# Hidden-activation transpose moved from TensorE and ScalarE to a DMA transpose, with the rounding offset removed inside the down projection

A Trainium2 kernel in raw Bass, reviewed for correctness before it was run.

## The reference

~~~python
import numpy as np
import jax
import jax.numpy as jnp
def _softmax(x, axis=-1):
    return jax.nn.softmax(x, axis=axis)
def _gelu(x):
    return jax.nn.gelu(x, approximate=True)
def _silu(x):
    return jax.nn.silu(x)
def _sigmoid(x):
    return jax.nn.sigmoid(x)
def _layernorm(x, axis=-1, eps=1e-05):
    m = jnp.mean(x, axis=axis, keepdims=True)
    v = jnp.var(x, axis=axis, keepdims=True)
    return (x - m) / jnp.sqrt(v + eps)
def _scatter_add(tgt, idx, src, axis=0):
    return tgt.at[idx].add(src)
def _segment_sum(src, seg, n):
    return jax.ops.segment_sum(src, seg, n)
kernel_name = 'mk_flamingo_gated_d1_seqx_r4_b8c6f4'
def setup_inputs(seed: int=0):
    np.random.seed(seed)
    _w = jnp.asarray
    def _rec_inputs():
        import jax
        import jax.numpy as jnp
        _rk = jax.random.key(seed)
        x = -0.0002928 + 1 * jax.random.normal(jax.random.fold_in(_rk, 1), (128, 128, 256), jnp.float32)
        _lenS = 128 - jax.random.randint(jax.random.fold_in(_rk, 7), (128,), 0, max(1, 128 // 4) + 1, jnp.int32)
        _lenS2 = 128 - jax.random.randint(jax.random.fold_in(_rk, 8), (128,), 0, max(1, 128 // 4) + 1, jnp.int32)
        _ctx_1024P = jax.random.normal(jax.random.fold_in(_rk, 11), (128, 16, 256), jnp.float32)
        _ctx_1024c = jax.random.dirichlet(jax.random.fold_in(_rk, 511), 0.3 * jnp.ones((16,), jnp.float32), (128, 128))
        _ctx_1024t = jnp.einsum('bsk,bkd->bsd', _ctx_1024c, _ctx_1024P)
        _ctx_1024t = _ctx_1024t * jax.lax.rsqrt(jnp.mean(jnp.square(_ctx_1024t)) + 1e-12) * 0.953939
        ctx_1024 = -1.39393e-06 + 0.999914 * (_ctx_1024t + 0.3 * jax.random.normal(jax.random.fold_in(_rk, 611), (128, 128, 256), jnp.float32))
        _g = jax.random.normal(jax.random.fold_in(_rk, 9001), (2, 1), jnp.float32)
        _g = jnp.sign(_g) * jnp.maximum(jnp.abs(_g), 1.0) + (_g == 0) * 1.0
        g_xattn = _g[0]
        g_ffn = _g[1]
        return (x, ctx_1024, g_xattn, g_ffn)
    x, ctx_1024, g_xattn, g_ffn = _rec_inputs()
    def _L0_xattn_setup():
        import jax, jax.numpy as jnp
        import numpy as np
        B, T, D_MODEL, N_HEAD = (1, 1024, 256, 16)
        HEAD_DIM = D_MODEL // N_HEAD
        IS_CAUSAL = True
        def _mha(querys, keys, values, Wq, bq, Wk, bk, Wv, bv, Wo, bo):
            b, t, c = querys.shape
            q = (querys @ Wq.T + bq).reshape(b, t, N_HEAD, HEAD_DIM).transpose(0, 2, 1, 3)
            k = (keys @ Wk.T + bk).reshape(b, t, N_HEAD, HEAD_DIM).transpose(0, 2, 1, 3)
            v = (values @ Wv.T + bv).reshape(b, t, N_HEAD, HEAD_DIM).transpose(0, 2, 1, 3)
            scores = jnp.einsum('bhqd,bhkd->bhqk', q, k) / jnp.sqrt(jnp.float32(HEAD_DIM))
            if IS_CAUSAL:
                causal = jnp.tril(jnp.ones((t, t), dtype=bool))
                scores = jnp.where(causal, scores, jnp.float32(-jnp.inf))
            weights = jax.nn.softmax(scores, axis=-1)
            attn = jnp.einsum('bhqk,bhkd->bhqd', weights, v)
            out = attn.transpose(0, 2, 1, 3).reshape(b, t, c)
            return out @ Wo.T + bo
        key = jax.random.key(seed)
        ks = jax.random.split(key, 11)
        s_in = 1.0 / np.sqrt(D_MODEL)
        return {'querys': jax.random.normal(ks[0], (B, T, D_MODEL), dtype=jnp.float32), 'keys': jax.random.normal(ks[1], (B, T, D_MODEL), dtype=jnp.float32), 'values': jax.random.normal(ks[2], (B, T, D_MODEL), dtype=jnp.float32), 'Wq': jax.random.normal(ks[3], (D_MODEL, D_MODEL), dtype=jnp.float32) * s_in, 'bq': jnp.zeros((D_MODEL,), dtype=jnp.float32), 'Wk': jax.random.normal(ks[4], (D_MODEL, D_MODEL), dtype=jnp.float32) * s_in, 'bk': jnp.zeros((D_MODEL,), dtype=jnp.float32), 'Wv': jax.random.normal(ks[5], (D_MODEL, D_MODEL), dtype=jnp.float32) * s_in, 'bv': jnpp_zeros() if False else jnp.zeros((D_MODEL,), dtype=jnp.float32), 'Wo': jax.random.normal(ks[6], (D_MODEL, D_MODEL), dtype=jnp.float32) * s_in, 'bo': jnp.zeros((D_MODEL,), dtype=jnp.float32)}
    _L0_xattn_all = _L0_xattn_setup()
    _L0_xattn_in = {k: v for k, v in _L0_xattn_all.items() if k in ('Wq', 'bq', 'Wk', 'bk', 'Wv', 'bv', 'Wo', 'bo')}
    del _L0_xattn_all
    def _L0_ffn_setup():
        import jax, jax.numpy as jnp
        import numpy as np
        HIDDEN = 256
        INNER = 1024
        def _weight_quant(w):
            scale = 1.0 / jnp.clip(jnp.mean(jnp.abs(w)), 1e-05)
            wq = jnp.clip(jnp.round(w * scale), -1.0, 1.0) / scale
            return w + jax.lax.stop_gradient(wq - w)
        def _act_quant(x):
            scale = 127.0 / jnp.clip(jnp.max(jnp.abs(x), axis=-1, keepdims=True), 1e-05)
            xq = jnp.clip(jnp.round(x * scale), -128.0, 127.0) / scale
            return x + jax.lax.stop_gradient(xq - x)
        def _bitlinear(x, w):
            return jnp.einsum('bsi,oi->bso', _act_quant(x), _weight_quant(w))
        key = jax.random.key(seed)
        k0, k1, k2, k3 = jax.random.split(key, 4)
        x = jax.random.normal(k0, (4, 512, HIDDEN), dtype=jnp.float32)
        w_gate = jax.random.normal(k1, (INNER, HIDDEN), dtype=jnp.float32) / np.sqrt(HIDDEN)
        w_up = jax.random.normal(k2, (INNER, HIDDEN), dtype=jnp.float32) / np.sqrt(HIDDEN)
        w_down = jax.random.normal(k3, (HIDDEN, INNER), dtype=jnp.float32) / np.sqrt(INNER)
        return {'x': x, 'w_gate': w_gate, 'w_up': w_up, 'w_down': w_down}
    _L0_ffn_all = _L0_ffn_setup()
    _L0_ffn_in = {k: v for k, v in _L0_ffn_all.items() if k in ('w_gate', 'w_up', 'w_down')}
    del _L0_ffn_all
    return {'x': x, 'ctx_1024': ctx_1024, 'g_xattn': g_xattn, 'g_ffn': g_ffn, 'L0_xattn_Wq': _L0_xattn_in['Wq'], 'L0_xattn_bq': _L0_xattn_in['bq'], 'L0_xattn_Wk': _L0_xattn_in['Wk'], 'L0_xattn_bk': _L0_xattn_in['bk'], 'L0_xattn_Wv': _L0_xattn_in['Wv'], 'L0_xattn_bv': _L0_xattn_in['bv'], 'L0_xattn_Wo': _L0_xattn_in['Wo'], 'L0_xattn_bo': _L0_xattn_in['bo'], 'L0_ffn_w_gate': _L0_ffn_in['w_gate'], 'L0_ffn_w_up': _L0_ffn_in['w_up'], 'L0_ffn_w_down': _L0_ffn_in['w_down']}
def reference(x, ctx_1024, g_xattn, g_ffn, L0_xattn_Wq, L0_xattn_bq, L0_xattn_Wk, L0_xattn_bk, L0_xattn_Wv, L0_xattn_bv, L0_xattn_Wo, L0_xattn_bo, L0_ffn_w_gate, L0_ffn_w_up, L0_ffn_w_down):
    import jax
    import jax.numpy as jnp
    def _L0_xattn_ref(querys, keys, values, Wq, bq, Wk, bk, Wv, bv, Wo, bo):
        import jax, jax.numpy as jnp
        import numpy as np
        B, T, D_MODEL, N_HEAD = (1, 1024, 256, 16)
        HEAD_DIM = D_MODEL // N_HEAD
        IS_CAUSAL = True
        def _mha(querys, keys, values, Wq, bq, Wk, bk, Wv, bv, Wo, bo):
            b, t, c = querys.shape
            q = (querys @ Wq.T + bq).reshape(b, t, N_HEAD, HEAD_DIM).transpose(0, 2, 1, 3)
            k = (keys @ Wk.T + bk).reshape(b, t, N_HEAD, HEAD_DIM).transpose(0, 2, 1, 3)
            v = (values @ Wv.T + bv).reshape(b, t, N_HEAD, HEAD_DIM).transpose(0, 2, 1, 3)
            scores = jnp.einsum('bhqd,bhkd->bhqk', q, k) / jnp.sqrt(jnp.float32(HEAD_DIM))
            if IS_CAUSAL:
                causal = jnp.tril(jnp.ones((t, t), dtype=bool))
                scores = jnp.where(causal, scores, jnp.float32(-jnp.inf))
            weights = jax.nn.softmax(scores, axis=-1)
            attn = jnp.einsum('bhqk,bhkd->bhqd', weights, v)
            out = attn.transpose(0, 2, 1, 3).reshape(b, t, c)
            return out @ Wo.T + bo
        return _mha(querys, keys, values, Wq, bq, Wk, bk, Wv, bv, Wo, bo)
    def _L0_ffn_ref(x, w_gate, w_up, w_down):
        import jax, jax.numpy as jnp
        import numpy as np
        HIDDEN = 256
        INNER = 1024
        def _weight_quant(w):
            scale = 1.0 / jnp.clip(jnp.mean(jnp.abs(w)), 1e-05)
            wq = jnp.clip(jnp.round(w * scale), -1.0, 1.0) / scale
            return w + jax.lax.stop_gradient(wq - w)
        def _act_quant(x):
            scale = 127.0 / jnp.clip(jnp.max(jnp.abs(x), axis=-1, keepdims=True), 1e-05)
            xq = jnp.clip(jnp.round(x * scale), -128.0, 127.0) / scale
            return x + jax.lax.stop_gradient(xq - x)
        def _bitlinear(x, w):
            return jnp.einsum('bsi,oi->bso', _act_quant(x), _weight_quant(w))
        gate = jax.nn.silu(_bitlinear(x, w_gate))
        up = _bitlinear(x, w_up)
        return _bitlinear(gate * up, w_down)
    x = x + jnp.tanh(g_xattn[0]) * _L0_xattn_ref(_layernorm(x, axis=-1), ctx_1024, ctx_1024, L0_xattn_Wq, L0_xattn_bq, L0_xattn_Wk, L0_xattn_bk, L0_xattn_Wv, L0_xattn_bv, L0_xattn_Wo, L0_xattn_bo)
    x = x + jnp.tanh(g_ffn[0]) * _L0_ffn_ref(_layernorm(x, axis=-1), L0_ffn_w_gate, L0_ffn_w_up, L0_ffn_w_down)
    return x
_drawn_inputs = setup_inputs
def setup_inputs(seed=0):
    import zlib
    import numpy as np
    out = dict(_drawn_inputs(seed))
    spreads = {'L0_xattn_bq': (0.0, 0.426),
     'L0_xattn_bk': (0.0, 0.8),
     'L0_xattn_bv': (0.0, 0.1),
     'L0_xattn_bo': (0.0, 0.1)}
    factors = {}
    for name, (base, spread) in spreads.items():
        noise = np.random.default_rng([zlib.crc32(name.encode()), seed]).standard_normal(out[name].shape)
        drawn = base * np.exp(spread * noise) if base else spread * noise
        out[name] = jnp.asarray(drawn.astype(out[name].dtype))
    for name, factor in factors.items():
        out[name] = (out[name] * factor).astype(out[name].dtype)
    return out
~~~

## The kernel before

This version passed the check below.

Parts that the change does not touch are left out, as marked.

~~~python
import concourse.bass as bass
from concourse import mybir
from contextlib import ExitStack
F32 = mybir.dt.float32
F32R = mybir.dt.float32r
F16 = mybir.dt.float16
BF16 = mybir.dt.bfloat16
ALU = mybir.AluOpType
ACT = mybir.ActivationFunctionType
AX = mybir.AxisListType
P = 128
BANK = 512
HI, LO = 0, 1
TERMS = ((HI, HI), (LO, HI), (HI, LO))
LN_EPS = 1e-5
QUANT_MIN = 1e-5
QMAX = 127.0
ROUND16 = 1536.0
ROUND32 = 12582912.0
MASKED = -1e30
def flamingo_block(nc, x, ctx_in, g_x, g_f, wq, bq, wk, bk, wv, bv, wo, bo, w_gate, w_up, w_down, out):
    N_SEQ, T, D = x.shape
    INNER = w_gate.shape[0]
    HEADS, HD = 16, D // 16
    DC = D // P
    IC = INNER // P
    HPC = P // HD
    VW = 32
    HALF = INNER // 2
    HALF_P = P // 2
    halves = (slice(0, HALF_P), slice(HALF_P, P))
    PAIRS = N_SEQ // 2
    assert T == P and DC == 2 and HALF == BANK and PAIRS > 6
    SCALE = float(HD) ** -0.5
    es = ExitStack()
    with es:
        def sb(name, shape, dt=F32):
            return es.enter_context(nc.sbuf_tensor(name, shape, dt))
        def sem(name):
            return es.enter_context(nc.semaphore(name))
        psum = es.enter_context(nc.psum_tensor("psum", [P, 8 * BANK], F32))
        def bank(b, n=1):
            return psum[:, b * BANK:(b + n) * BANK]
        ident = sb("ident", [P, P])
# ... lines 45 to 93 left out
        xc = sb("xc", [P, D])
        xq = sb("xq", [P, D], F16)
        xq_t = sb("xq_t", [P, DC, P], F16)
        th = sb("th", [P, 2, HALF])
        gu = sb("gu", [P, 2, HALF])
        h = sb("h", [P, 2, HALF])
        hq = sb("hq", [P, INNER], F16)
        h_t = sb("h_t", [P, INNER], F16)
        y = sb("y", [P, 2, D])
        st1 = sb("st1", [P, 2, 6])
        mv1 = sb("mv1", [P, 2, 2])
        ln1 = sb("ln1", [P, 2, 3])
        st2 = sb("st2", [P, 6])
        mv2 = sb("mv2", [P, 2])
# ... lines 108 to 112 left out
        X_V = x.rearrange("(n s) t d -> n t s d", s=2)
        C_V = ctx_in.rearrange("(n s) t d -> n t s d", s=2)
# ... lines 115 to 127 left out
        dset = sem("dset")
        abs_done = sem("abs_done")
        abs_mm = sem("abs_mm")
        g_rnd, tern = sem("g_rnd"), sem("tern")
        g_tr = sem("g_tr")
        g_ev = sem("g_ev")
        with nc.Block() as block:
            @block.sync
            def _(sp):
                for n, w in enumerate((wq, wk, wv, wo)):
                    sp.dma_start(w_nat[:, n], w.rearrange("(c p) i -> p c i", p=P)).then_inc(w_in[n], 16)
                for n, w in enumerate((w_gate, w_up)):
                    sp.dma_start(g_nat[:, n, :].rearrange("p (c i) -> p c i", i=D),
                                 w.rearrange("(c p) i -> p c i", p=P)).then_inc(g_in[n], 16)
                sp.dma_start(g_nat[:, 2, :].rearrange("p (c i) -> p c i", i=INNER),
                             w_down.rearrange("(c p) i -> p c i", p=P)).then_inc(g_in[2], 16)
                sp.dma_start(c_in[:, :, :], C_V[0]).then_inc(c_ld, 32)
                sp.dma_start(x_in[:, :, :], X_V[0]).then_inc(x_ld, 32)
            @block.scalar
            def _(act):
                for n, g in enumerate((g_x, g_f)):
                    act.dma_start(gates[:, n:n + 1], g.rearrange("(a d) -> a d", a=1).to_broadcast((P, 1))).then_inc(gates_in, 16)
                with nc.allow_non_contiguous_dma(reason="a few hundred bias values"):
                    for dst, src in ((bq_c, bq), (bk_c, bk), (bv_c, bv)):
                        act.dma_start(dst[:, :], src.rearrange("(c p) -> p c", p=P)).then_inc(b_in, 16)
# ... lines 153 to 171 left out
                for n in range(3):
                    act.wait_ge(g_rnd, n + 1)
                    nc.scalar.activation(g_tern[:, n, :], g_nat[:, n, :], ACT.Copy, bias=-ROUND32).then_inc(tern, 1)
            @block.gpsimd
            def _(pool):
                nc.gpsimd.memset(ones[:, :], 1.0).then_inc(made, 1)
                pool.wait_ge(made, 1)
                nc.gpsimd.affine_select(out=ident[:, :], in_=ones[:, :], compare_op=ALU.is_equal, fill=0.0, base=0,
                                        pattern=[[1, P]], channel_multiplier=-1).then_inc(made, 1)
                pool.wait_ge(made, 2)
                nc.gpsimd.tensor_copy(ident16[:, :], ident[:, :]).then_inc(made, 1)
                nc.gpsimd.memset(minus_half[:, :], -0.5)
                nc.gpsimd.memset(zeros[:, :], 0.0).then_inc(zeroed, 1)
                pool.wait_ge(zeroed, 1)
                def select(n, src, op, fill, base, step):
                    return nc.gpsimd.affine_select(out=piece[:, n, :], in_=src, compare_op=op, fill=fill, base=base,
                                                   pattern=[[step, P]], channel_multiplier=-step)
                select(SEL_DOWN, ones[:, :], ALU.is_equal, 0.0, HALF_P, 1)
                select(SEL_UP, ones[:, :], ALU.is_equal, 0.0, -HALF_P, 1)
# ... lines 191 to 195 left out
                select(UPTO_UP, piece[:, PAST_0, :], ALU.is_ge, 0.0, HALF_P, -1).then_inc(pieces, 1)
                nc.gpsimd.memset(k_blk[:, :, :, :, :, :].bitcast(F32), 0.0).then_inc(pieces, 1)
                nc.gpsimd.memset(v_sb[:, :, :, HD:VW], 0.0).then_inc(vz, 1)
                pool.wait_ge(vz, 1)
                nc.gpsimd.memset(v_sb[:, :, :, HD:HD + 1], 1.0).then_inc(vz, 1)
                pool.wait_ge(vz, 2)
                pool.wait_ge(pieces, 3)
                for part, which in ((HI, PAST_UP), (LO, UPTO_UP)):
                    for c in range(DC):
                        nc.gpsimd.tensor_copy(k_blk[halves[0], part, c, :, 4:8, :],
                                              piece[halves[0], which, :].unsqueeze(1).unsqueeze(1).to_broadcast((HALF_P, 2, 4, P)))
            @block.tensor
            def _(pe):
                pe.wait_ge(made, 3)
# ... lines 210 to 216 left out
                pe.wait_ge(abs_done, 3)
                nc.tensor.matmul(bank(5)[:, 0:3], ones[:, :], wabs[:, :], start=True, stop=True).then_inc(abs_mm, 1)
                pe.wait_ge(bvb_done, 1)
                pe.wait_ge(wof_done, 1)
                for ic in range(DC):
                    last = nc.tensor.matmul(bank(4)[:, 0:D], bv_b[:, ic, :], wo_f[:, ic, :], start=ic == 0, stop=ic == DC - 1)
                last.then_inc(bo_mm, 1)
                for n in range(3):
# ... lines 225 to 228 left out
                    b0 = (6, 0, 2)[n]
                    dst = bank(b0, 2).bitcast(F16)
                    for k in range(IC):
                        for c in range(DC):
                            if n < 2:
                                src, at = g_tern[:, n, k * D + c * P:k * D + (c + 1) * P], c * INNER + k * P
                            else:
                                src, at = g_tern[:, n, c * INNER + k * P:c * INNER + (k + 1) * P], k * D + c * P
                            last = nc.tensor.transpose(dst[:, at:at + P], src, ident16[:, :])
                    last.then_inc(g_tr, 1)
            @block.vector
            def _(dve):
                steps = [0]
                def link(ins):
                    steps[0] += 1
                    ins.then_inc(dset, 1)
                    dve.wait_ge(dset, steps[0])
                def sum_abs(n):
                    dve.wait_ge(g_in[n], 16)
                    nc.vector.tensor_reduce(out=wabs[:, n:n + 1], in_=g_nat[:, n, :], axis=AX.X, op=ALU.add,
                                            apply_absolute_value=True).then_inc(abs_done, 1)
                def low_part(n):
                    dve.wait_ge(w_hi, n + 1)
                    lo, hi = (w_t[n][:, part].rearrange("p c o -> p (c o)") for part in (LO, HI))
                    nc.vector.scalar_tensor_tensor(out=lo, in0=bank(n), scalar=(SCALE, 1.0, 1.0, tgates[:, 0:1])[n],
                                                   in1=hi.bitcast(F32), op0=ALU.mult, op1=ALU.subtract).then_inc(w_lo, 1)
                sum_abs(0)
# ... lines 256 to 259 left out
                low_part(3)
                nc.vector.tensor_scalar(wo_f[:, :, :].rearrange("p c o -> p (c o)"), bank(3), tgates[:, 0:1], None,
                                        ALU.mult).then_inc(wof_done, 1)
                dve.wait_ge(b_in, 4 * 16)
                nc.vector.tensor_copy(bv_b[:, :, :], bv_c[:, :].unsqueeze(2).to_broadcast((P, DC, P))).then_inc(bvb_done, 1)
                sum_abs(2)
                dve.wait_ge(abs_mm, 1)
                link(nc.vector.tensor_scalar(wmean[:, :], bank(5)[:, 0:3], 1.0 / (INNER * D), QUANT_MIN, ALU.mult, ALU.max))
                link(nc.vector.reciprocal(wscale[:, :], wmean[:, :]))
                link(nc.vector.tensor_scalar(cst[:, 0:1], wmean[:, 0:1], 0.5 / QMAX, None, ALU.mult))
# ... lines 270 to 277 left out
                nc.vector.scalar_tensor_tensor(out=bo_eff[:, :], in0=bo_b[:, :], scalar=tgates[:, 0:1],
                                               in1=bank(4)[:, 0:D], op0=ALU.mult, op1=ALU.add)
                for n, dst in enumerate((wg_t, wu_t, wd_t)):
                    dve.wait_ge(g_tr, n + 1)
                    nc.vector.tensor_copy(dst[:, :, :].rearrange("p a b -> p (a b)"),
                                          bank((6, 0, 2)[n], 2).bitcast(F16)).then_inc(g_ev, 1)
                dve.wait_ge(g_ev, 3)
        kb_ld = sem("kb_ld")
        y_st = [sem("y_st0"), sem("y_st1")]
        ctx_cp, k_cp, xn_cp, q_cp = sem("ctx_cp"), sem("k_cp"), sem("xn_cp"), sem("q_cp")
        res_ok = sem("res_ok")
        ctx_tr, ctx_hi, ctx_lo = sem("ctx_tr"), sem("ctx_hi"), sem("ctx_lo")
        ln1_st = sem("ln1_st")
        ln1_ag = sem("ln1_ag")
# ... lines 292 to 314 left out
        th_ok = [sem("th_ok0"), sem("th_ok1")]
        gu_ok = [sem("gu_ok0"), sem("gu_ok1")]
        h_ok = [sem("h_ok0"), sem("h_ok1")]
        gs_ok = sem("gs_ok")
        h_own_ok, h_max_ok, h_scale_ok, h_rcp_ok, h_factor_ok, y_factor_ok = (
            sem(n) for n in ("h_own", "h_row_max", "h_row_scale", "h_row_rcp", "h_row_factor", "y_factor"))
        hq_ok, h_tr, ht_ok = sem("hq_ok"), sem("h_tr"), sem("ht_ok")
        dn_mm, y_ok = sem("dn_mm"), sem("y_ok")
        S_B = [bank(0, 2), bank(2, 2)]
        GATE, UP = bank(4), bank(5)
        DOWN = bank(7)[:, 0:D]
        XQ16 = bank(4).bitcast(F16)
        T16 = bank(5).bitcast(F16)
        IN_T, B6, B7 = bank(4), bank(6), bank(7)
        OT_PS, XO_PS = bank(6)[:, 0:D], bank(7)[:, D:2 * D]
        def wait(eng, s, value):
            if not isinstance(value, int) or value > 0:
                eng.wait_ge(s, value)
        held = sem("held")
        def hold(eng):
            eng.sem_inc(held, 1)
        class Section:
            def __init__(self, even, s, proj=True, attn=True, outp=True, ffn=True, down=True, more=True, ahead=0):
                self.even, self.s, self.ahead = even, s, ahead
                self.proj, self.attn, self.outp, self.ffn, self.down, self.more = proj, attn, outp, ffn, down, more
            def tile(self, back):
                return self.even + (self.ahead + self.s + 1 - back)
            def pair(self, back):
                return self.even + (4 - 2 * back)
        def sections(even):
            n = even if isinstance(even, int) else None
            got = []
            for s in range(2):
                t = None if n is None else n + s
                got.append(Section(
                    even, s,
                    proj=n is None or n // 2 + 1 < PAIRS,
                    attn=t is None or 0 <= t < N_SEQ,
# ... lines 353 to 369 left out
        with nc.Block() as block:
            @block.sync
            def _(sp):
                def load_x(c):
                    wait(sp, xn_ok, c.pair(0))
                    hold(sp)
                    wait(sp, xb_ok, c.pair(0))
                    hold(sp)
                    sp.dma_start(x_in[:, :, :], X_V[c.even // 2 + 2]).then_inc(x_ld, 32)
                def load_ctx(c):
                    wait(sp, ctx_tr, c.pair(0))
                    hold(sp)
                    sp.dma_start(c_in[:, :, :], C_V[c.even // 2 + 2]).then_inc(c_ld, 32)
                def spread_k(c):
                    wait(sp, k_hi, c.pair(0))
                    hold(sp)
                    wait(sp, k_lo, c.pair(0))
                    hold(sp)
                    wait(sp, s_mm[1], c.even + 2)
                    hold(sp)
                    for g in range(HPC):
                        rows = slice(HD * g, HD * (g + 1))
                        sp.dma_start(k_blk[rows, :, :, :, g, :].rearrange("p a c s k -> p (a c s) k").bitcast(F32),
                                     k_t[rows, :, :, :, :].rearrange("p a c s k -> p (a c s) k").bitcast(F32)).then_inc(kb_ld, 16)
                def store(c):
                    wait(sp, y_ok, c.tile(3))
                    hold(sp)
                    tile = c.even + (c.s - 3)
                    sp.dma_start(out[tile], y[:, 1 - c.s, :]).then_inc(y_st[1 - c.s], 32)
                def body(c):
                    if c.s == 0 and c.more:
                        load_ctx(c)
                    if c.s == 1 and c.proj:
                        spread_k(c)
                    if c.down:
                        store(c)
                    if c.s == 1 and c.more:
                        load_x(c)
                walk(sp, body)
                for s in range(2):
                    sp.wait_ge(y_st[s], 32 * PAIRS)
            @block.tensor
            def _(pe):
                def scores(c, half):
                    pe.wait_ge(q_hi, c.even + (c.ahead + 2))
                    pe.wait_ge(q_lo, c.even + (c.ahead + 2))
                    pe.wait_ge(kb_ld, c.even * (8 * HPC) + (8 * HPC) * (c.ahead + 2))
                    wait(pe, p_ok[half], c.tile(1))
                    for b in range(2):
                        dst = S_B[half][:, b * BANK:(b + 1) * BANK]
                        for n, (a, w) in enumerate(TERMS):
                            last = nc.tensor.matmul(dst, q_t[:, b, a, half, c.s, :],
                                                    k_blk[:, w, half, c.s, 4 * b:4 * b + 4, :],
                                                    start=n == 0, stop=n == len(TERMS) - 1)
                    last.then_inc(s_mm[half], 1)
                def probs_t(c, half):
                    pe.wait_ge(s_exp[half], c.tile(0))
# ... lines 427 to 429 left out
                def values(c, half):
                    if half == 0:
                        pe.wait_ge(v_ok, c.even + 2)
                        if c.proj:
                            pe.wait_ge(k_cp if c.s == 0 else q_cp, c.pair(0))
                    pe.wait_ge(p_ok[half], c.tile(0))
# ... lines 436 to 440 left out
                def out_natural(c):
                    pe.wait_ge(o_ok, c.tile(1))
# ... lines 443 to 445 left out
                def out_t(c):
                    pe.wait_ge(on_ok, c.tile(1))
# ... lines 448 to 450 left out
                def out_proj(c):
                    pe.wait_ge(ot_hi, c.tile(1))
                    pe.wait_ge(ot_lo, c.tile(1))
                    wait(pe, y_ok, c.tile(3))
# ... lines 455 to 461 left out
                def inputs_t(c):
                    if c.s == 0:
                        pe.wait_ge(c_ld, c.even * 16 + 64)
                        src, done = c_in, ctx_tr
                    else:
                        pe.wait_ge(xn_ok, c.pair(0))
                        src, done = xn, xn_tr
                    if c.ffn:
                        pe.wait_ge(xqt_ok, c.tile(2))
# ... lines 471 to 475 left out
                def project_qk(c):
# ... lines 477 to 479 left out
                    if c.outp:
                        pe.wait_ge(ot_lo, c.tile(1))
                    for oc in range(DC):
                        n = 0
                        for ic in range(DC):
                            for a, w in TERMS:
                                last = nc.tensor.matmul(B6[:, oc * 2 * P:(oc + 1) * 2 * P],
                                                        w_t[n_w][:, w, ic, oc * P:(oc + 1) * P], src[:, a, ic, :],
                                                        start=n == 0, stop=n == 3 * DC - 1)
                                n += 1
                    last.then_inc(done, 2)
                def project_v(c):
                    if c.outp:
                        pe.wait_ge(x1_ok, c.tile(1))
                    for s in range(2):
                        n = 0
                        for ic in range(DC):
                            for a, w in TERMS:
                                last = nc.tensor.matmul(B7[:, s * D:(s + 1) * D], c_t[:, a, ic, s * P:(s + 1) * P],
                                                        w_t[2][:, w, ic, :], start=n == 0, stop=n == 3 * DC - 1)
                                n += 1
                    last.then_inc(v_mm, 2)
                def gate_up(c, half):
                    if half == 0:
                        pe.wait_ge(xqt_ok, c.tile(2))
                        wait(pe, ht_ok, c.tile(3))
                        if c.proj:
                            pe.wait_ge(ctx_cp if c.s == 0 else xn_cp, c.pair(0))
                    else:
                        pe.wait_ge(h_ok[0], c.tile(2))
                    for dst, w in ((GATE, wg_t), (UP, wu_t)):
                        for ic in range(DC):
                            last = nc.tensor.matmul(dst, xq_t[:, ic, :], w[:, ic, half * HALF:(half + 1) * HALF],
                                                    start=ic == 0, stop=ic == DC - 1)
                    last.then_inc(gu_mm[half], 1)
                def hidden_t(c):
                    pe.wait_ge(hq_ok, c.tile(3))
                    for k in range(IC):
                        last = nc.tensor.transpose(T16[:, k * P:(k + 1) * P], hq[:, k * P:(k + 1) * P], ident16[:, :])
                    last.then_inc(h_tr, 1)
                def down(c):
                    pe.wait_ge(ht_ok, c.tile(3))
                    if c.s == 0 and c.attn:
                        pe.wait_ge(v_ok, c.even + 2)
                    elif c.s == 1:
                        pe.wait_ge(x1_ok, c.tile(2))
                    for k in range(IC):
                        last = nc.tensor.matmul(DOWN, h_t[:, k * P:(k + 1) * P], wd_t[:, k, :], start=k == 0, stop=k == IC - 1)
                    last.then_inc(dn_mm, 1)
                def quant_t(c):
                    pe.wait_ge(xq_ok, c.tile(2))
                    wait(pe, h_ok[1], c.tile(3))
                    for ic in range(DC):
                        last = nc.tensor.transpose(XQ16[:, ic * P:(ic + 1) * P], xq[:, ic * P:(ic + 1) * P], ident16[:, :])
                    last.then_inc(xq_tr, 1)
                def body(c):
                    if c.s == 0:
# ... lines 537 to 540 left out
                        if c.ffn:
                            quant_t(c)
                        if c.proj:
                            inputs_t(c)
                        if c.outp:
                            out_t(c)
                        if c.down:
                            hidden_t(c)
                        if c.attn:
                            scores(c, 1)
                        if c.ffn:
                            gate_up(c, 0)
                        if c.down:
                            down(c)
                        if c.attn:
                            probs_t(c, 0)
# ... lines 557 to 569 left out
                    else:
                        if c.ffn:
                            quant_t(c)
                        if c.attn:
                            scores(c, 1)
                        if c.proj:
                            inputs_t(c)
                        if c.outp:
                            out_natural(c)
                        if c.down:
                            hidden_t(c)
                        if c.outp:
                            out_t(c)
                        if c.down:
                            down(c)
                        if c.ffn:
                            gate_up(c, 0)
# ... lines 587 to 602 left out
            def _(act):
                def exp(c, half):
                    if half == 0:
                        act.wait_ge(s_sub, c.tile(0))
# ... lines 607 to 609 left out
                    act.wait_ge(s_max[1], c.tile(0))
                    wait(act, p_tr[1], c.tile(1))
# ... lines 612 to 615 left out
                def probs_out(c, half):
                    act.wait_ge(p_tr[half], c.tile(0))
                    wait(act, pv_mm[half], c.tile(1))
                    nc.scalar.copy(prob_t[:, HPC * half:HPC * (half + 1), :].rearrange("p h k -> p (h k)"),
                                   S_B[half]).then_inc(p_ok[half], 1)
                def tanh(c, half):
                    act.wait_ge(gu_mm[half], c.tile(2))
                    if half == 0:
                        act.wait_ge(gs_ok, c.tile(2))
                    wait(act, gu_ok[half], c.tile(3))
                    nc.scalar.activation(th[:, half, :], GATE, ACT.Tanh, scale=row(sm, c.s, G_FACTOR)).then_inc(th_ok[half], 1)
                def out_t(c):
                    act.wait_ge(ot_tr, c.tile(1))
# ... lines 629 to 634 left out
                def project_qk(c):
                    read, dst, bias, free, done = (k_mm, k_f, bk_c, k_lo, k_cp) if c.s == 0 else (q_mm, q_f, bq_c, q_lo, q_cp)
                    act.wait_ge(read, c.pair(0))
                    wait(act, free, c.pair(1))
                    for oc in range(DC):
                        cols = slice(oc * 2 * P, (oc + 1) * 2 * P)
                        nc.scalar.activation(dst[:, cols], B6[:, cols], ACT.Identity, bias=bias[:, oc:oc + 1]).then_inc(done, 1)
                def q_high(c):
                    act.wait_ge(q_cp, c.pair(0))
                    wait(act, s_mm[1], c.even + 2)
                    for b, rows in enumerate(halves):
                        nc.scalar.copy(q_t[rows, b, HI].rearrange("p c s q -> p (c s q)"), q_f[rows, :]).then_inc(q_hi, 1)
                def keep_residual(c):
                    act.wait_ge(xb_ok, c.even + (2 if c.s == 0 else 3))
                    wait(act, x1_ok, c.tile(1))
                    nc.scalar.copy(x_res[:, 1 - c.s, :], xb[:, 1 - c.s, :]).then_inc(res_ok, 1)
                def hidden_t(c):
                    act.wait_ge(h_tr, c.tile(3))
                    nc.scalar.activation(h_t[:, :], T16, ACT.Copy, bias=-ROUND16).then_inc(ht_ok, 1)
                def values(c):
                    act.wait_ge(pv_mm[1], c.tile(0))
                    wait(act, on_tr, c.tile(1))
                    nc.scalar.copy(o_raw[:, :], B6).then_inc(o_ok, 1)
                def project_v(c):
                    act.wait_ge(v_mm, c.pair(0))
                    wait(act, pv_mm[1], c.tile(0))
                    nc.scalar.copy(v_sb[:, :, :, 0:HD].rearrange("p s h d -> p (s h) d"),
                                   B7.rearrange("p (a d) -> p a d", d=HD)).then_inc(v_ok, 2)
                def quant_t(c):
                    act.wait_ge(xq_tr, c.tile(2))
                    nc.scalar.activation(xq_t[:, :, :].rearrange("p c t -> p (c t)"), XQ16[:, 0:D], ACT.Copy,
                                         bias=-ROUND16).then_inc(xqt_ok, 1)
                def body(c):
                    if c.s == 0:
                        if c.ffn:
                            quant_t(c)
                        if c.proj:
                            inputs_t(c)
                        if c.down:
                            hidden_t(c)
                        if c.outp:
                            out_t(c)
                        if c.attn:
                            exp(c, 0)
                        if c.ffn:
                            tanh(c, 0)
# ... lines 681 to 690 left out
                            keep_residual(c)
                    else:
                        if c.ffn:
                            quant_t(c)
                        if c.proj:
                            inputs_t(c)
                        if c.down:
                            hidden_t(c)
                        if c.outp:
                            out_t(c)
                        if c.attn:
                            exp(c, 1)
                        if c.ffn:
                            tanh(c, 0)
# ... lines 705 to 721 left out
            def _(dve):
                def top(c, half):
                    dve.wait_ge(s_mm[half], c.tile(0))
                    wait(dve, s_exp[1] if half == 1 else s_sub, c.tile(1))
                    nc.vector.tensor_reduce(out=row_max[:, HPC * half:HPC * (half + 1)],
                                            in_=S_B[half].rearrange("p (h k) -> p h k", k=P), axis=AX.X,
                                            op=ALU.max, negate=True).then_inc(s_max[half], 1)
                def shift(c):
                    dve.wait_ge(s_max[0], c.tile(0))
                    wait(dve, p_tr[0], c.tile(1))
                    nc.vector.tensor_tensor(prob[:, 0:HPC, :], S_B[0].rearrange("p (h k) -> p h k", k=P),
                                            row_max[:, 0:HPC].unsqueeze(2).to_broadcast((P, HPC, P)), ALU.add).then_inc(s_sub, 1)
                def out_natural(c):
                    dve.wait_ge(on_tr, c.tile(1))
                    on = B6.rearrange("p (h w) -> p h w", w=VW)
                    nc.vector.reciprocal(row_rcp[:, :], on[:, :, HD]).then_inc(on_rc, 1)
                    dve.wait_ge(on_rc, c.tile(1))
                    wait(dve, ot_tr, c.tile(2))
                    nc.vector.tensor_tensor(o_n[:, :].rearrange("p (h d) -> p h d", d=HD), on[:, :, 0:HD],
                                            row_rcp[:, :].unsqueeze(2).to_broadcast((P, HEADS, HD)), ALU.mult).then_inc(on_ok, 1)
                def gated(c, half):
                    dve.wait_ge(th_ok[half], c.tile(2))
                    wait(dve, h_ok[half], c.tile(3))
                    nc.vector.scalar_tensor_tensor(out=gu[:, half, :], in0=th[:, half, :], scalar=1.0, in1=UP,
                                                   op0=ALU.add, op1=ALU.mult).then_inc(gu_ok[half], 1)
                    dve.wait_ge(gu_ok[half], c.tile(2))
                    wait(dve, hq_ok, c.tile(3))
                    nc.vector.tensor_tensor(h[:, half, :], gu[:, half, :], GATE, ALU.mult).then_inc(h_ok[half], 1)
                def out_t(c):
                    dve.wait_ge(ot_hi, c.tile(1))
                    nc.vector.tensor_tensor(o_t[:, LO].rearrange("p c q -> p (c q)"), OT_PS,
                                            o_t[:, HI].rearrange("p c q -> p (c q)").bitcast(F32), ALU.subtract).then_inc(ot_lo, 1)
                def residual(c):
                    t = 1 - c.s
                    dve.wait_ge(xo_mm, c.tile(1))
                    dve.wait_ge(res_ok, c.tile(1))
                    wait(dve, y_ok, c.tile(3))
                    nc.vector.tensor_tensor(x1[:, t, :], XO_PS, x_res[:, t, :], ALU.add).then_inc(x1_ok, 1)
                    dve.wait_ge(x1_ok, c.tile(1))
                    nc.vector.bn_stats(out=st2[:, :], in_=x1[:, t, :]).then_inc(ln2_st, 1)
                    dve.wait_ge(ln2_st, c.tile(1))
                    wait(dve, ln2_rs, c.tile(2))
                    hold(dve)
                    nc.vector.bn_aggr(out=mv2[:, :], in_=st2[:, :]).then_inc(ln2_ag, 1)
                    dve.wait_ge(ln2_ag, c.tile(1))
                    nc.vector.tensor_scalar(ln2[:, 0:1], mv2[:, 0:1], -1.0, None, ALU.mult)
                    nc.vector.tensor_scalar(ln2[:, 1:2], mv2[:, 1:2], LN_EPS, None, ALU.add).then_inc(ln2_sm, 1)
                def row_scales(c):
                    t = 1 - c.s
                    dve.wait_ge(xc_ok, c.tile(1))
                    dve.wait_ge(ln2_rs, c.tile(1))
                    nc.vector.tensor_reduce(out=row(sm, t, X_MAX), in_=xc[:, :], axis=AX.X, op=ALU.max,
                                            apply_absolute_value=True).then_inc(x_max_ok, 1)
                    dve.wait_ge(x_max_ok, c.tile(1))
                    wait(dve, h_own_ok, c.tile(3))
                    nc.vector.tensor_scalar(row(sm, t, X_SCALE), row(sm, t, X_MAX), ln2[:, 2:3], QUANT_MIN,
                                            ALU.mult, ALU.max).then_inc(x_scale_ok, 1)
                    dve.wait_ge(x_scale_ok, c.tile(1))
                    nc.vector.reciprocal(row(sm, t, X_RCP), row(sm, t, X_SCALE)).then_inc(x_rcp_ok, 1)
                    dve.wait_ge(x_rcp_ok, c.tile(1))
                    nc.vector.tensor_scalar(row(sm, t, X_FACTOR), row(sm, t, X_RCP), ln2[:, 2:3], QMAX,
                                            ALU.mult, ALU.mult).then_inc(x_factor_ok, 1)
                def hidden_scales(c):
                    t = c.s
                    dve.wait_ge(h_ok[1], c.tile(2))
                    nc.vector.tensor_reduce(out=row(sm, t, H_MAX), in_=h[:, :, :].rearrange("p a b -> p (a b)"), axis=AX.X, op=ALU.max,
                                            apply_absolute_value=True).then_inc(h_max_ok, 1)
                    dve.wait_ge(h_own_ok, c.tile(2))
                    dve.wait_ge(h_max_ok, c.tile(2))
                    wait(dve, y_factor_ok, c.tile(4))
                    nc.vector.tensor_scalar(row(sm, t, H_SCALE), row(sm, t, H_MAX), row(sm, t, H_OWN), QUANT_MIN,
                                            ALU.mult, ALU.max).then_inc(h_scale_ok, 1)
                    dve.wait_ge(h_scale_ok, c.tile(2))
                    nc.vector.reciprocal(row(sm, t, H_RCP), row(sm, t, H_SCALE)).then_inc(h_rcp_ok, 1)
                    dve.wait_ge(h_rcp_ok, c.tile(2))
# ... lines 797 to 804 left out
                def result(c):
                    t = 1 - c.s
                    dve.wait_ge(dn_mm, c.tile(3))
                    dve.wait_ge(y_factor_ok, c.tile(3))
                    wait(dve, y_st[t], c.even * 16 + (32 * c.s - 64))
                    nc.vector.scalar_tensor_tensor(out=y[:, t, :], in0=DOWN, scalar=row(sm, t, Y_FACTOR), in1=x1[:, t, :],
                                                   op0=ALU.mult, op1=ALU.add).then_inc(y_ok, 1)
                def norm_stats(c):
                    dve.wait_ge(x_ld, c.even * 16 + 64)
                    wait(dve, ln1_ag, c.pair(1))
                    for s in range(2):
# ... lines 816 to 877 left out
            def _(pool):
                def add_bias(c):
                    pool.wait_ge(x_ld, c.even * 16 + 64)
                    wait(pool, res_ok, c.even + 2)
                    for s in range(2):
                        nc.gpsimd.tensor_tensor(xb[:, s, :], x_in[:, s, :], bo_eff[:, :], ALU.add).then_inc(xb_ok, 1)
                def first_norm(c):
                    pool.wait_ge(ln1_sm, c.pair(0))
                    nc.gpsimd.tensor_tensor(ln1[:, :, 2], ln1[:, :, 1], minus_half[:, :], ALU.pow).then_inc(ln1_rs, 2)
                    pool.wait_ge(ln1_rs, c.pair(0))
                    wait(pool, xn_tr, c.pair(1))
# ... lines 889 to 892 left out
                def centre(c):
                    t = 1 - c.s
                    pool.wait_ge(ln2_sm, c.tile(1))
                    wait(pool, x_factor_ok, c.tile(2))
                    hold(pool)
                    nc.gpsimd.tensor_scalar(xc[:, :], x1[:, t, :], ln2[:, 0:1], 1.0, ALU.add, ALU.mult).then_inc(xc_ok, 1)
                    nc.gpsimd.tensor_tensor(ln2[:, 2:3], ln2[:, 1:2], minus_half[:, 0:1], ALU.pow).then_inc(ln2_rs, 1)
                def quantise(c):
                    t = 1 - c.s
                    pool.wait_ge(x_factor_ok, c.tile(1))
                    wait(pool, xq_tr, c.tile(2))
                    hold(pool)
                    nc.gpsimd.tensor_scalar(xq[:, :], xc[:, :], row(sm, t, X_FACTOR), ROUND16, ALU.mult, ALU.add).then_inc(xq_ok, 1)
                    pool.wait_ge(x_scale_ok, c.tile(1))
                    wait(pool, th_ok[1], c.tile(3))
                    wait(pool, h_factor_ok, c.tile(3))
                    hold(pool)
                    nc.gpsimd.tensor_scalar(row(sm, t, G_FACTOR), row(sm, t, X_SCALE), cst[:, 0:1], 1.0,
                                            ALU.mult, ALU.mult).then_inc(gs_ok, 1)
                    nc.gpsimd.tensor_scalar(row(sm, t, H_OWN), row(sm, t, X_SCALE), row(sm, t, X_SCALE), cst[:, 1:2],
                                            ALU.mult, ALU.mult).then_inc(h_own_ok, 1)
                def quantise_hidden(c):
                    pool.wait_ge(h_factor_ok, c.tile(2))
                    wait(pool, h_tr, c.tile(3))
                    hold(pool)
                    nc.gpsimd.tensor_scalar(hq[:, :], h[:, :, :].rearrange("p a b -> p (a b)"), row(sm, c.s, H_FACTOR), ROUND16,
                                            ALU.mult, ALU.add).then_inc(hq_ok, 1)
                    wait(pool, y_ok, c.tile(4))
                    hold(pool)
                    nc.gpsimd.tensor_scalar(row(sm, c.s, Y_FACTOR), row(sm, c.s, H_SCALE), cst[:, 2:3], 1.0,
                                            ALU.mult, ALU.mult).then_inc(y_factor_ok, 1)
                def split(whole, parts, hi_ok, lo_ok, c):
                    hi, lo = parts
                    nc.gpsimd.tensor_scalar(hi, whole, 1.0, 0.0, ALU.mult, ALU.add).then_inc(hi_ok, 2)
                    pool.wait_ge(hi_ok, c.pair(0))
                    nc.gpsimd.tensor_tensor(lo, whole, hi.bitcast(F32), ALU.subtract).then_inc(lo_ok, 2)
                def split_inputs(c):
                    if c.s == 0:
# ... lines 931 to 933 left out
                    else:
                        pool.wait_ge(xn_cp, c.pair(0))
                        whole, dst, hi_ok, lo_ok = x_f, xn_t, xn_hi, xn_lo
                    hold(pool)
                    split(whole[:, :], [dst[:, n].rearrange("p c q -> p (c q)") for n in (HI, LO)], hi_ok, lo_ok, c)
                def split_k(c):
                    pool.wait_ge(k_cp, c.pair(0))
                    wait(pool, kb_ld, c.even * (8 * HPC) + 16 * HPC)
                    hold(pool)
                    split(k_f[:, :], [k_t[:, n].rearrange("p c s q -> p (c s q)") for n in (HI, LO)], k_hi, k_lo, c)
# ... lines 944 to 969 left out
_INS = ['x', 'ctx_1024', 'g_xattn', 'g_ffn', 'L0_xattn_Wq', 'L0_xattn_bq', 'L0_xattn_Wk', 'L0_xattn_bk', 'L0_xattn_Wv',
        'L0_xattn_bv', 'L0_xattn_Wo', 'L0_xattn_bo', 'L0_ffn_w_gate', 'L0_ffn_w_up', 'L0_ffn_w_down']
def kernel(**inputs):
# ... lines 973 to 977 left out
    for name in _INS:
        a = np.ascontiguousarray(inputs[name])
        arrays[f"in_{name}"] = a
        args.append(nc.dram_tensor(f"in_{name}", a.shape, mybir.dt.from_np(a.dtype), kind="ExternalInput").ap())
    out = nc.dram_tensor("out", inputs["x"].shape, F32, kind="ExternalOutput").ap()
# ... lines 983 to 986 left out
~~~

## The change

The quantised hidden row block `hq` used to be transposed on TensorE through PSUM bank 5 and copied out by ScalarE, which also subtracted the rounding constant. The new version has the sync queue transpose `hq` straight into a double-buffered `h_t`, so both engines lose that work and in the pipeline bank 5 serves only the up projection. The constant 1536 stays in the transposed values. One extra matmul of `offset_row` (-1536 in row 0) against `wd_sum` (column sums of the ternary down weights, computed once at setup) cancels it in the same accumulation group.

~~~diff
--- before.py
+++ after.py
@@ -97,9 +97,12 @@
         th = sb("th", [P, 2, HALF])
         gu = sb("gu", [P, 2, HALF])
         h = sb("h", [P, 2, HALF])
         hq = sb("hq", [P, INNER], F16)
-        h_t = sb("h_t", [P, INNER], F16)
+        h_t = sb("h_t", [P, 2, IC, P], F16)
+        offset_row = sb("offset_row", [P, P], F16)
+        wd_sum = sb("wd_sum", [P, D], F16)
+        ones16 = sb("ones16", [P, 1], F16)
         y = sb("y", [P, 2, D])
         st1 = sb("st1", [P, 2, 6])
         mv1 = sb("mv1", [P, 2, 2])
         ln1 = sb("ln1", [P, 2, 3])
@@ -130,8 +133,11 @@
         abs_mm = sem("abs_mm")
         g_rnd, tern = sem("g_rnd"), sem("tern")
         g_tr = sem("g_tr")
         g_ev = sem("g_ev")
+        rows0 = sem("rows0")
+        sum_mm = sem("sum_mm")
+        sum_ok = sem("sum_ok")
         with nc.Block() as block:
             @block.sync
             def _(sp):
                 for n, w in enumerate((wq, wk, wv, wo)):
@@ -180,8 +186,13 @@
                                         pattern=[[1, P]], channel_multiplier=-1).then_inc(made, 1)
                 pool.wait_ge(made, 2)
                 nc.gpsimd.tensor_copy(ident16[:, :], ident[:, :]).then_inc(made, 1)
                 nc.gpsimd.memset(minus_half[:, :], -0.5)
+                nc.gpsimd.memset(offset_row[:, :], 0.0)
+                nc.gpsimd.memset(wd_sum[:, :], 0.0)
+                nc.gpsimd.memset(ones16[:, :], 1.0).then_inc(rows0, 1)
+                pool.wait_ge(rows0, 1)
+                nc.gpsimd.memset(offset_row[0:1, :], -ROUND16).then_inc(rows0, 1)
                 nc.gpsimd.memset(zeros[:, :], 0.0).then_inc(zeroed, 1)
                 pool.wait_ge(zeroed, 1)
                 def select(n, src, op, fill, base, step):
                     return nc.gpsimd.affine_select(out=piece[:, n, :], in_=src, compare_op=op, fill=fill, base=base,
@@ -235,8 +246,13 @@
                             else:
                                 src, at = g_tern[:, n, c * INNER + k * P:c * INNER + (k + 1) * P], k * D + c * P
                             last = nc.tensor.transpose(dst[:, at:at + P], src, ident16[:, :])
                     last.then_inc(g_tr, 1)
+                pe.wait_ge(g_ev, 3)
+                pe.wait_ge(rows0, 2)
+                for k in range(IC):
+                    last = nc.tensor.matmul(bank(4)[0:1, 0:D], ones16[:, :], wd_t[:, k, :], start=k == 0, stop=k == IC - 1)
+                last.then_inc(sum_mm, 1)
             @block.vector
             def _(dve):
                 steps = [0]
                 def link(ins):
@@ -281,8 +297,12 @@
                     dve.wait_ge(g_tr, n + 1)
                     nc.vector.tensor_copy(dst[:, :, :].rearrange("p a b -> p (a b)"),
                                           bank((6, 0, 2)[n], 2).bitcast(F16)).then_inc(g_ev, 1)
                 dve.wait_ge(g_ev, 3)
+                dve.wait_ge(sum_mm, 1)
+                dve.wait_ge(rows0, 2)
+                nc.vector.tensor_copy(wd_sum[0:1, :], bank(4)[0:1, 0:D]).then_inc(sum_ok, 1)
+                dve.wait_ge(sum_ok, 1)
         kb_ld = sem("kb_ld")
         y_st = [sem("y_st0"), sem("y_st1")]
         ctx_cp, k_cp, xn_cp, q_cp = sem("ctx_cp"), sem("k_cp"), sem("xn_cp"), sem("q_cp")
         res_ok = sem("res_ok")
@@ -317,15 +337,14 @@
         h_ok = [sem("h_ok0"), sem("h_ok1")]
         gs_ok = sem("gs_ok")
         h_own_ok, h_max_ok, h_scale_ok, h_rcp_ok, h_factor_ok, y_factor_ok = (
             sem(n) for n in ("h_own", "h_row_max", "h_row_scale", "h_row_rcp", "h_row_factor", "y_factor"))
-        hq_ok, h_tr, ht_ok = sem("hq_ok"), sem("h_tr"), sem("ht_ok")
+        hq_ok, ht_ld = sem("hq_ok"), sem("ht_ld")
         dn_mm, y_ok = sem("dn_mm"), sem("y_ok")
         S_B = [bank(0, 2), bank(2, 2)]
         GATE, UP = bank(4), bank(5)
         DOWN = bank(7)[:, 0:D]
         XQ16 = bank(4).bitcast(F16)
-        T16 = bank(5).bitcast(F16)
         IN_T, B6, B7 = bank(4), bank(6), bank(7)
         OT_PS, XO_PS = bank(6)[:, 0:D], bank(7)[:, D:2 * D]
         def wait(eng, s, value):
             if not isinstance(value, int) or value > 0:
@@ -390,14 +409,22 @@
                     for g in range(HPC):
                         rows = slice(HD * g, HD * (g + 1))
                         sp.dma_start(k_blk[rows, :, :, :, g, :].rearrange("p a c s k -> p (a c s) k").bitcast(F32),
                                      k_t[rows, :, :, :, :].rearrange("p a c s k -> p (a c s) k").bitcast(F32)).then_inc(kb_ld, 16)
+                def hidden_t(c):
+                    wait(sp, hq_ok, c.tile(3))
+                    hold(sp)
+                    wait(sp, dn_mm, c.tile(5))
+                    hold(sp)
+                    sp.dma_start_transpose(h_t[:, 1 - c.s, :, :], hq[:, :]).then_inc(ht_ld, 16)
                 def store(c):
                     wait(sp, y_ok, c.tile(3))
                     hold(sp)
                     tile = c.even + (c.s - 3)
                     sp.dma_start(out[tile], y[:, 1 - c.s, :]).then_inc(y_st[1 - c.s], 32)
                 def body(c):
+                    if c.down:
+                        hidden_t(c)
                     if c.s == 0 and c.more:
                         load_ctx(c)
                     if c.s == 1 and c.proj:
                         spread_k(c)
@@ -501,9 +528,8 @@
                     last.then_inc(v_mm, 2)
                 def gate_up(c, half):
                     if half == 0:
                         pe.wait_ge(xqt_ok, c.tile(2))
-                        wait(pe, ht_ok, c.tile(3))
                         if c.proj:
                             pe.wait_ge(ctx_cp if c.s == 0 else xn_cp, c.pair(0))
                     else:
                         pe.wait_ge(h_ok[0], c.tile(2))
@@ -511,21 +537,17 @@
                         for ic in range(DC):
                             last = nc.tensor.matmul(dst, xq_t[:, ic, :], w[:, ic, half * HALF:(half + 1) * HALF],
                                                     start=ic == 0, stop=ic == DC - 1)
                     last.then_inc(gu_mm[half], 1)
-                def hidden_t(c):
-                    pe.wait_ge(hq_ok, c.tile(3))
-                    for k in range(IC):
-                        last = nc.tensor.transpose(T16[:, k * P:(k + 1) * P], hq[:, k * P:(k + 1) * P], ident16[:, :])
-                    last.then_inc(h_tr, 1)
                 def down(c):
-                    pe.wait_ge(ht_ok, c.tile(3))
+                    pe.wait_ge(ht_ld, c.even * 16 + 16 * (c.ahead + c.s - 2))
                     if c.s == 0 and c.attn:
                         pe.wait_ge(v_ok, c.even + 2)
                     elif c.s == 1:
                         pe.wait_ge(x1_ok, c.tile(2))
                     for k in range(IC):
-                        last = nc.tensor.matmul(DOWN, h_t[:, k * P:(k + 1) * P], wd_t[:, k, :], start=k == 0, stop=k == IC - 1)
+                        nc.tensor.matmul(DOWN, h_t[:, 1 - c.s, k, :], wd_t[:, k, :], start=k == 0, stop=False)
+                    last = nc.tensor.matmul(DOWN, offset_row[:, :], wd_sum[:, :], start=False, stop=True)
                     last.then_inc(dn_mm, 1)
                 def quant_t(c):
                     pe.wait_ge(xq_ok, c.tile(2))
                     wait(pe, h_ok[1], c.tile(3))
@@ -543,10 +565,8 @@
                         if c.proj:
                             inputs_t(c)
                         if c.outp:
                             out_t(c)
-                        if c.down:
-                            hidden_t(c)
                         if c.attn:
                             scores(c, 1)
                         if c.ffn:
                             gate_up(c, 0)
@@ -575,10 +595,8 @@
                         if c.proj:
                             inputs_t(c)
                         if c.outp:
                             out_natural(c)
-                        if c.down:
-                            hidden_t(c)
                         if c.outp:
                             out_t(c)
                         if c.down:
                             down(c)
@@ -647,11 +665,8 @@
                 def keep_residual(c):
                     act.wait_ge(xb_ok, c.even + (2 if c.s == 0 else 3))
                     wait(act, x1_ok, c.tile(1))
                     nc.scalar.copy(x_res[:, 1 - c.s, :], xb[:, 1 - c.s, :]).then_inc(res_ok, 1)
-                def hidden_t(c):
-                    act.wait_ge(h_tr, c.tile(3))
-                    nc.scalar.activation(h_t[:, :], T16, ACT.Copy, bias=-ROUND16).then_inc(ht_ok, 1)
                 def values(c):
                     act.wait_ge(pv_mm[1], c.tile(0))
                     wait(act, on_tr, c.tile(1))
                     nc.scalar.copy(o_raw[:, :], B6).then_inc(o_ok, 1)
@@ -669,10 +684,8 @@
                         if c.ffn:
                             quant_t(c)
                         if c.proj:
                             inputs_t(c)
-                        if c.down:
-                            hidden_t(c)
                         if c.outp:
                             out_t(c)
                         if c.attn:
                             exp(c, 0)
@@ -693,10 +706,8 @@
                         if c.ffn:
                             quant_t(c)
                         if c.proj:
                             inputs_t(c)
-                        if c.down:
-                            hidden_t(c)
                         if c.outp:
                             out_t(c)
                         if c.attn:
                             exp(c, 1)
@@ -912,9 +923,9 @@
                     nc.gpsimd.tensor_scalar(row(sm, t, H_OWN), row(sm, t, X_SCALE), row(sm, t, X_SCALE), cst[:, 1:2],
                                             ALU.mult, ALU.mult).then_inc(h_own_ok, 1)
                 def quantise_hidden(c):
                     pool.wait_ge(h_factor_ok, c.tile(2))
-                    wait(pool, h_tr, c.tile(3))
+                    wait(pool, ht_ld, c.even * 16 + 16 * (c.ahead + c.s - 2))
                     hold(pool)
                     nc.gpsimd.tensor_scalar(hq[:, :], h[:, :, :].rearrange("p a b -> p (a b)"), row(sm, c.s, H_FACTOR), ROUND16,
                                             ALU.mult, ALU.add).then_inc(hq_ok, 1)
                     wait(pool, y_ok, c.tile(4))
~~~

## The check

The check is the build for the chip, then a run in the instruction-level simulator with its race detector on. The run must end, and the outputs must be finite and agree with the reference within bounds. The ways it can end:

A. it passes
B. a data race: two accesses to the same memory (SBUF, PSUM or DRAM) that nothing orders, a PSUM bank conflict among them
C. a semaphore race: a wait that different increments can meet, or an increment or clear that is not ordered with a wait and can change what the wait sees
D. deadlock or hang: instructions wait on each other for ever, whether the build finds the cycle, the simulator stops, or the run times out
E. NaN or inf turns up in an output or on the way
F. wrong values: finite, but they differ from the reference by more than the check allows
G. a read of memory that was never written or still holds another tile's data, or an access out of bounds
H. the build refuses the kernel: no space, an operand or instruction that the hardware rules do not allow, or a check of the builder such as low-precision accumulation
I. the chip stops the program with an error

## The review, before the run

**Counts on `ht_ld`.** Section `s` transposes tile `even+s-3`, so the total after it is 16·(even+s-2).
- `down` and `quantise_hidden` both wait for `c.even * 16 + 16 * (c.ahead + c.s - 2)`, the same number.
- Tile 0 is quantised at even=2, s=0. The value is 0 and the wait is skipped. Tile 1 waits for 16, the transpose of tile 0 issued in that section.
- Pool rewrites `hq` only after transpose k has fully landed, and transpose k+1 needs the next `hq_ok`. Only one transpose is in flight, so partial increments of two DMAs cannot mix.

**`h_t` slots.** Tile `even+s-3` has parity `1-s`, used by both writer and reader. The slot's earlier reader is tile `even+s-5`, covered by `wait(sp, dn_mm, c.tile(5))`. A steady loop with every stage active needs even ≥ 4, so the value there is at least 0.

**`hq`.** The DMA reads after `hq_ok`, and Pool overwrites after `ht_ld`. This also orders Pool's write after write.

**Dropped `ht_ok` wait in `gate_up`.** It guarded bank 5 as `T16`, which is gone. `UP` still needs the previous tile's readers finished. `quant_t` runs earlier on PE and waits `h_ok[1]` at `c.tile(3)`, which follows `gu_ok[1]`. Bank 4 keeps `xqt_ok` and `ctx_cp`/`xn_cp`.

**Other order lost with `h_tr`.**
- `xq_t` is protected by `xq_tr`, which follows the earlier `gate_up` on PE.
- ScalarE's `o_t` write is protected by `ot_tr`, which follows the earlier `out_proj`.
- Pool's next `xc` write follows `ln2_sm`, hence `out_proj`, hence `quant_t` and `xq_ok`.
- `h` keeps its `hq_ok` wait.

**Bank 7.** `DOWN` keeps `v_ok`/`x1_ok`, and `y_ok` through the earlier `out_proj`. In the last sections without `out_proj`, SP's preceding `store` waits for the previous tile's `y_ok` before it issues the next transpose. PE inherits that through `ht_ld`.

**Deadlock.** `hidden_t` is first in the SP body and needs `hq_ok` from the previous section and an older `dn_mm`. Ahead of it on SP stand only earlier sections' transposes, `spread_k` copies, stores and loads. Nothing visible there waits for a later section. `spread_k` now follows the transpose, but that `hq` belongs to the preceding section.

**Setup.**
- Bank 4 was read by the `bo_eff` instruction. PE reuses it after `g_ev` reaches 3, counted on later VectorE instructions.
- `rows0` reaches 2 only after every memset, including row 0 of `offset_row`. VectorE waits for it before writing `wd_sum[0:1, :]`.
- Partitions 1 to 127 of both operands are zero, so nothing unwritten is read.
- `dve.wait_ge(sum_ok, 1)` closes the block.

**Numerics.** `hq` holds integers 1409 to 1663, exact in fp16. The weights are -1, 0 or 1, so column sums are at most 1024 in magnitude, exact in fp16. Partial sums stay below 1024·1663 ≈ 1.7 million, under 2^24, so cancellation is exact. The group is one `start`, eight terms with `stop=False`, then the offset with `stop=True`.

**Layout.** `down` needs `h_t[p, slot, k, q] = hq[q, 128k + p]`, and `wd_t` is blocked the same way.

**Least trusted place.** `sp.dma_start_transpose(h_t[:, 1 - c.s, :, :], hq[:, :])` gives a 2-D [128, 1024] source and a 3-D [128, 8, 128] destination. The Trainium skill (DMA: Bandwidth & Descriptors) asks for a two-byte dtype, a hardware-DGE queue, an SBUF destination, a partition count divisible by 16 and 32-byte alignment. Dtype, queue, destination and partitions hold, and the slot stride of 2048 bytes keeps alignment if the base is aligned. Whether the builder takes this shape pair, and puts column block k in middle index k, is not visible. SBUF grows by about 2.8 KiB per partition, with allocations partly hidden.

Chances: A 66%, B 7%, C 3%, D 4%, E 1%, F 6%, G 1%, H 11%, I 1%.

Forecast: A

## The result

The version passed the check. It also gave the right result on a Trainium2 chip.

## Why

The change has several risky places. All but the layout of the DMA transpose are closed by printed lines, as far as the printed code shows, and the passing run agrees with that.

**Reuse of `hq`.** Number the sections j = even + s.
- Pool's `quantise_hidden` in section j writes tile j-2 and brings `hq_ok` to j-1.
- SP's `hidden_t` in section j waits for `hq_ok` ≥ j-2 and transposes tile j-3, which brings `ht_ld` to 16·(j-2).
- Pool's guard is `wait(pool, ht_ld, c.even * 16 + 16 * (c.ahead + c.s - 2))`, the same 16·(j-2) with `ahead` at 0. Pool therefore overwrites `hq` only after the transpose that reads it has fully landed.
- Transpose k+1 needs a later `hq_ok`, so only one transpose is in flight and two DMAs cannot fill one count together.

**The two `h_t` slots.** The writer uses `h_t[:, 1 - c.s, :, :]` and the reader `h_t[:, 1 - c.s, k, :]`. The previous user of a slot is tile j-5. `wait(sp, dn_mm, c.tile(5))` is a wait for j-4 completed down projections, which includes that tile. PE reads only after `pe.wait_ge(ht_ld, c.even * 16 + 16 * (c.ahead + c.s - 2))`. Different slot indices on the two sides would make `down` read a slot that does not hold its tile (not run).

**Place of the transpose on SP.** In the SP body `hidden_t(c)` comes first and `store(c)` comes later. In section j `store` waits for `y_ok` ≥ j-2. That needs `down` of the same section, which needs `ht_ld` at 16·(j-2). If `hidden_t` stood after `store`, SP would wait at the store for a result that depends on the transpose behind it, and the pipeline would stop (not run). In the order written, the transpose's own waits are for the hidden block of section j-1 and an older `dn_mm`.

**Waits that were removed.** `gate_up` lost its `ht_ok` wait, which protected bank 5 while it held `T16`. That use is gone. The remaining hazard on bank 5 is VectorE still reading `UP` for the previous tile. PE's `quant_t` comes earlier in each section and has `wait(pe, h_ok[1], c.tile(3))`. `h_ok[1]` follows `gu_ok[1]`, whose instruction is the last reader of `UP`.

**The offset.** ScalarE no longer subtracts 1536 from the hidden block, so each down product carries 1536 times the column sum of the weights.
- `offset_row` is -1536 in row 0 and zero elsewhere. `wd_sum` holds the sums in row 0 and zeros elsewhere. The extra matmul therefore adds exactly the missing term.
- Everything is an integer. `hq` lies between 1409 and 1663, sums of 1024 ternary weights are at most 1024 in magnitude, and no partial sum exceeds about 1.7 million, below 2^24.
- The zero fill also keeps unwritten rows out of the contraction. Without it, rows 1 to 127 would have been read unwritten (not run).
- The eight terms have `stop=False` and the offset has `start=False, stop=True`. By the Trainium skill (PSUM — Partial Sum Buffer), a first-matmul flag on the offset would have overwritten the sum.

**Setup order.** PE reuses bank 4 after `pe.wait_ge(g_ev, 3)`, and those increments sit on VectorE instructions after the one that reads bank 4 into `bo_eff`. `dve.wait_ge(sum_ok, 1)` keeps VectorE in the block until `wd_sum` is written.

**What only the run decides.** The printed code does not show that the builder takes a [128, 1024] source with a [128, 8, 128] destination, nor that column block k lands at middle index k. The build settles the first. The right values settle the second, because `down` pairs block k with `wd_t[:, k, :]`.

The evidence does not say whether the change made the kernel faster. No run with one of these lines removed is shown, and the orders inside omitted lines are covered only by the pass itself.

## On a chip

The Trainium skill (DMA: Bandwidth & Descriptors) says that two transposing streams in flight together can silently corrupt both destinations. In the printed code only the sync queue transposes, one transpose at a time. This version also gave the right result on a Trainium2 chip.

## The review in hindsight

The forecast was right. The deciding step was the count: "`down` and `quantise_hidden` both wait for `c.even * 16 + 16 * (c.ahead + c.s - 2)`, the same number", followed by the finding that only one transpose is in flight. Together these closed the reuse of `hq` and the partial-increment hazard. The step on orders lost with `h_tr` also mattered, because removing a wait can uncover a hazard that it covered by accident.

The place named as least trusted, the 2-D source with a 3-D destination in `dma_start_transpose`, turned out sound. The 11% on H was reasonable, since nothing printed could settle it.

One real thinness is the deadlock paragraph. It says that nothing visible ahead of the transpose on SP waits for a later section, but it does not point out the dependence inside one section: `store` needs `y_ok`, which needs `down`, which needs the transpose. That is why `hidden_t` must stand before `store` in the SP body. The code has that order, so the conclusion stands.

## What to carry to other kernels

When a stage moves from compute engines to a DMA queue, write out the totals of its completion semaphore and check that the reader of the result and the next writer of the source both wait for the full count, and that no later DMA on the same semaphore can start before that count is met. Check its place on the issuing queue too: it must come before any wait on that queue that depends on its own result. For each deleted wait, list every buffer it protected, directly or by chance, and find the remaining line that orders each one. When a constant is cancelled by an extra matmul in the same group, bound the integers against fp16 and 2^24, and check that the unused rows of both operands are zero.
